# Rebalancing the software pipeline of the three attention layers: layer normalisation of the first two moved to GpSimd, the ELU tail of the third delayed by one slot, work within each slot reordered

A Trainium2 kernel in raw Bass, reviewed for correctness before it was run.

## The reference

~~~python
import numpy as np
import jax
import jax.numpy as jnp
def _softmax(x, axis=-1):
    return jax.nn.softmax(x, axis=axis)
def _gelu(x):
    return jax.nn.gelu(x, approximate=True)
def _silu(x):
    return jax.nn.silu(x)
def _sigmoid(x):
    return jax.nn.sigmoid(x)
def _layernorm(x, axis=-1, eps=1e-05):
    m = jnp.mean(x, axis=axis, keepdims=True)
    v = jnp.var(x, axis=axis, keepdims=True)
    return (x - m) / jnp.sqrt(v + eps)
def _scatter_add(tgt, idx, src, axis=0):
    return tgt.at[idx].add(src)
def _segment_sum(src, seg, n):
    return jax.ops.segment_sum(src, seg, n)
kernel_name = 'mk_adj_resnorm_d4_adj_r2_89043f'
def setup_inputs(seed: int=0):
    np.random.seed(seed)
    _w = jnp.asarray
    def _rec_inputs():
        import jax
        import jax.numpy as jnp
        _gk = jax.random.key(seed)
        x = -0.0002928 + 1 * jax.random.normal(jax.random.fold_in(_gk, 1), (16, 512, 128), jnp.float32)
        _w = (1.0 + jnp.arange(512, dtype=jnp.float32)) ** (-0.5)
        _w = _w / _w.mean()
        _pij = jnp.clip(0.03125 * _w[:, None] * _w[None, :], 0.0, 1.0)
        _a = jax.random.uniform(jax.random.fold_in(_gk, 2), (16, 512, 512)) < _pij
        adj = _a.astype(jnp.int32)
        return (x, adj)
    x, adj = _rec_inputs()
    def _L0_gnn_setup():
        import jax, jax.numpy as jnp
        import numpy as np
        NEG_INF = -1000000000.0
        LEAKY_SLOPE = 0.2
        key = jax.random.key(seed)
        k1, k2, k3, k4 = jax.random.split(key, 4)
        B, N, D_in, D_out = (8, 1024, 128, 128)
        x = jax.random.normal(k1, (B, N, D_in), dtype=jnp.float32)
        adj_matrix = jax.random.randint(k2, (B, N, N), 0, 2, dtype=jnp.int32)
        W = jax.random.normal(k3, (D_out, D_in), dtype=jnp.float32) / np.sqrt(D_in)
        a = jax.random.normal(k4, (1, 2 * D_out), dtype=jnp.float32) / np.sqrt(2 * D_out)
        return {'x': x, 'adj_matrix': adj_matrix, 'W': W, 'a': a}
    _L0_gnn_all = _L0_gnn_setup()
    _L0_gnn_in = {k: v for k, v in _L0_gnn_all.items() if k in ('W', 'a')}
    del _L0_gnn_all
    def _L1_gnn_setup():
        import jax, jax.numpy as jnp
        import numpy as np
        B, N, F_IN, F_OUT = (8, 1024, 128, 128)
        ALPHA = 0.2
        NEG_BIG = -9000000000000000.0
        key = jax.random.key(seed)
        k1, k2, k3, k4 = jax.random.split(key, 4)
        x = jax.random.normal(k1, (B, N, F_IN), dtype=jnp.float32)
        adj = jax.random.randint(k2, (B, N, N), 0, 2, dtype=jnp.int32)
        gain = 1.414
        lim_W = gain * np.sqrt(6.0 / (F_IN + F_OUT))
        W = jax.random.uniform(k3, (F_IN, F_OUT), dtype=jnp.float32, minval=-lim_W, maxval=lim_W)
        lim_a = gain * np.sqrt(6.0 / (2 * F_OUT + 1))
        a = jax.random.uniform(k4, (2 * F_OUT, 1), dtype=jnp.float32, minval=-lim_a, maxval=lim_a)
        return {'x': x, 'adj': adj, 'W': W, 'a': a}
    _L1_gnn_all = _L1_gnn_setup()
    _L1_gnn_in = {k: v for k, v in _L1_gnn_all.items() if k in ('W', 'a')}
    del _L1_gnn_all
    def _L2_gnn_setup():
        import jax, jax.numpy as jnp
        import numpy as np
        B, N, IN_F, OUT_F = (8, 1024, 128, 128)
        ALPHA = 0.2
        NEG_INF = -1000000000.0
        key = jax.random.key(seed)
        ks = jax.random.split(key, 8)
        h = jax.random.normal(ks[0], (B, N, IN_F), dtype=jnp.float32)
        adj = jax.random.randint(ks[1], (B, N, N), 0, 2, dtype=jnp.int32)
        W_w = jax.random.normal(ks[2], (OUT_F, IN_F), dtype=jnp.float32) * (1.414 / np.sqrt(IN_F + OUT_F))
        W_b = jnp.zeros((OUT_F,), dtype=jnp.float32)
        ai_w = jax.random.normal(ks[3], (1, OUT_F), dtype=jnp.float32) * (1.414 / np.sqrt(OUT_F + 1))
        ai_b = jnp.zeros((1,), dtype=jnp.float32)
        aj_w = jax.random.normal(ks[4], (1, OUT_F), dtype=jnp.float32) * (1.414 / np.sqrt(OUT_F + 1))
        aj_b = jnp.zeros((1,), dtype=jnp.float32)
        return {'h': h, 'adj': adj, 'W_w': W_w, 'W_b': W_b, 'ai_w': ai_w, 'ai_b': ai_b, 'aj_w': aj_w, 'aj_b': aj_b}
    _L2_gnn_all = _L2_gnn_setup()
    _L2_gnn_in = {k: v for k, v in _L2_gnn_all.items() if k in ('W_w', 'W_b', 'ai_w', 'ai_b', 'aj_w', 'aj_b')}
    del _L2_gnn_all
    def _L3_gnn_setup():
        import jax, jax.numpy as jnp
        import numpy as np
        B, N, D_IN, D_OUT, R = (8, 1024, 128, 128, 4)
        key = jax.random.key(seed)
        k1, k2, k3, k4 = jax.random.split(key, 4)
        x = jax.random.normal(k1, (B, N, D_IN), dtype=jnp.float32)
        adj = jnp.zeros((1,), dtype=jnp.float32)
        relation = jax.random.randint(k2, (B, N, N), 0, R + 1, dtype=jnp.int32)
        weight = jax.random.normal(k3, (R, D_IN, D_OUT), dtype=jnp.float32) * 0.05
        bias = jax.random.normal(k4, (D_OUT,), dtype=jnp.float32) * 0.05
        return {'x': x, 'adj': adj, 'relation': relation, 'weight': weight, 'bias': bias}
    _L3_gnn_all = _L3_gnn_setup()
    _L3_gnn_in = {k: v for k, v in _L3_gnn_all.items() if k in ('adj', 'weight', 'bias')}
    del _L3_gnn_all
    return {'x': x, 'adj': adj, 'L0_gnn_W': _L0_gnn_in['W'], 'L0_gnn_a': _L0_gnn_in['a'], 'L1_gnn_W': _L1_gnn_in['W'], 'L1_gnn_a': _L1_gnn_in['a'], 'L2_gnn_W_w': _L2_gnn_in['W_w'], 'L2_gnn_W_b': _L2_gnn_in['W_b'], 'L2_gnn_ai_w': _L2_gnn_in['ai_w'], 'L2_gnn_ai_b': _L2_gnn_in['ai_b'], 'L2_gnn_aj_w': _L2_gnn_in['aj_w'], 'L2_gnn_aj_b': _L2_gnn_in['aj_b'], 'L3_gnn_adj': _L3_gnn_in['adj'], 'L3_gnn_weight': _L3_gnn_in['weight'], 'L3_gnn_bias': _L3_gnn_in['bias']}
def reference(x, adj, L0_gnn_W, L0_gnn_a, L1_gnn_W, L1_gnn_a, L2_gnn_W_w, L2_gnn_W_b, L2_gnn_ai_w, L2_gnn_ai_b, L2_gnn_aj_w, L2_gnn_aj_b, L3_gnn_adj, L3_gnn_weight, L3_gnn_bias):
    import jax
    import jax.numpy as jnp
    def _L0_gnn_ref(x, adj_matrix, W, a):
        import jax, jax.numpy as jnp
        import numpy as np
        NEG_INF = -1000000000.0
        LEAKY_SLOPE = 0.2
        h = jnp.einsum('bnd,od->bno', x, W)
        D = h.shape[-1]
        a_left, a_right = (a[0, :D], a[0, D:])
        e = (h @ a_left)[:, :, None] + (h @ a_right)[:, None, :]
        e = jnp.where(e > 0, e, LEAKY_SLOPE * e)
        e = jnp.where(adj_matrix == 0, NEG_INF, e)
        alpha = jax.nn.softmax(e, axis=-1)
        return jnp.einsum('bij,bjd->bid', alpha, h)
    def _L1_gnn_ref(x, adj, W, a):
        import jax, jax.numpy as jnp
        import numpy as np
        B, N, F_IN, F_OUT = (8, 1024, 128, 128)
        ALPHA = 0.2
        NEG_BIG = -9000000000000000.0
        h = jnp.einsum('bnf,fo->bno', x, W)
        a1 = a[:F_OUT, 0]
        a2 = a[F_OUT:, 0]
        s1 = h @ a1
        s2 = h @ a2
        e = jax.nn.leaky_relu(s1[:, :, None] + s2[:, None, :], negative_slope=ALPHA)
        att = jnp.where(adj > 0, e, jnp.float32(NEG_BIG))
        att = jax.nn.softmax(att, axis=1)
        h_prime = jnp.einsum('bij,bjo->bio', att, h)
        return jax.nn.elu(h_prime)
    def _L2_gnn_ref(h, adj, W_w, W_b, ai_w, ai_b, aj_w, aj_b):
        import jax, jax.numpy as jnp
        import numpy as np
        B, N, IN_F, OUT_F = (8, 1024, 128, 128)
        ALPHA = 0.2
        NEG_INF = -1000000000.0
        Wh = jnp.einsum('bni,oi->bno', h, W_w) + W_b
        Wh1 = jnp.einsum('bnf,of->bno', Wh, ai_w) + ai_b
        Wh2 = jnp.einsum('bnf,of->bno', Wh, aj_w) + aj_b
        e = Wh1 + jnp.swapaxes(Wh2, 1, 2)
        e = jnp.where(e >= 0, e, ALPHA * e)
        attention = jnp.where(adj > 0, e, NEG_INF)
        attention = jax.nn.softmax(attention, axis=2)
        h_hat = jnp.einsum('bnm,bmf->bnf', attention, Wh)
        return jax.nn.elu(h_hat)
    def _L3_gnn_ref(x, adj, relation, weight, bias):
        import jax, jax.numpy as jnp
        import numpy as np
        B, N, D_IN, D_OUT, R = (8, 1024, 128, 128, 4)
        rel_ids = jnp.arange(1, weight.shape[0] + 1, dtype=relation.dtype)
        masks = (relation[None] == rel_ids[:, None, None, None]).astype(x.dtype)
        h = jnp.einsum('rbnm,bmd->rbnd', masks, x)
        y = jnp.einsum('rbnd,rdo->bno', h, weight)
        return y + bias
    x = _layernorm(x + _L0_gnn_ref(x, adj, L0_gnn_W, L0_gnn_a), axis=-1)
    x = _layernorm(x + _L1_gnn_ref(x, adj, L1_gnn_W, L1_gnn_a), axis=-1)
    x = _layernorm(x + _L2_gnn_ref(x, adj, L2_gnn_W_w, L2_gnn_W_b, L2_gnn_ai_w, L2_gnn_ai_b, L2_gnn_aj_w, L2_gnn_aj_b), axis=-1)
    x = _layernorm(x + _L3_gnn_ref(x, L3_gnn_adj, adj, L3_gnn_weight, L3_gnn_bias), axis=-1)
    return x
_drawn_inputs = setup_inputs
def setup_inputs(seed=0):
    import zlib
    import numpy as np
    out = dict(_drawn_inputs(seed))
    spreads = {'L2_gnn_W_b': (0.0, 0.1)}
    factors = {'L3_gnn_bias': 4.1}
    for name, (base, spread) in spreads.items():
        noise = np.random.default_rng([zlib.crc32(name.encode()), seed]).standard_normal(out[name].shape)
        drawn = base * np.exp(spread * noise) if base else spread * noise
        out[name] = jnp.asarray(drawn.astype(out[name].dtype))
    for name, factor in factors.items():
        out[name] = (out[name] * factor).astype(out[name].dtype)
    return out
~~~

## The kernel before

This version passed the check below.

Parts that the change does not touch are left out, as marked.

~~~python
from contextlib import ExitStack
import concourse.bass as bass
from concourse import mybir
F32 = mybir.dt.float32
BF16 = mybir.dt.bfloat16
I32 = mybir.dt.int32
ALU = mybir.AluOpType
ACT = mybir.ActivationFunctionType
AX = mybir.AxisListType
P = 128
G = 16
N = 512
D = 128
C = N // P
REL = 4
EPS = 1e-5
SLOPE = 0.2
R_MAX = 5.5e34
TINY = 1e-37
LAYERS = 3
UNROLL = 4
S1, S2, DEG = 129, 130, 131
LOOP_START, LOOP_END = 4, 12
TILT, FULL, BIAS, Z, RZ = 3, 4, 5, 6, 7
class Item:
    def __init__(self, l, g, r):
        self.l, self.g, self.r, self.b = l, g, r % 4, r % 2
        self.done = g + (G * l + 1)
        self.of_layer = g + 1
def item(n):
    return Item(n // G, n % G, n % G) if n >= 0 else None
def build(nc, x, adj, adj_rows, w0, w0t, a0, w1, w1t, a1, w2, w2t, a2, b2, ab2, w3, b3, out):
    ctx = ExitStack()
    with ctx:
        def sb(name, shape, dt=F32):
            return ctx.enter_context(nc.sbuf_tensor(name, shape, dt))
        def pb(name, shape, dt=F32):
            return ctx.enter_context(nc.psum_tensor(name, shape, dt))
        sems = {}
        def sem(name):
            if name not in sems:
                sems[name] = ctx.enter_context(nc.semaphore(name))
            return sems[name]
        X = sb("X", [P, G, C, D])
        MT = sb("MT", [P, G, C, N], BF16)
# ... lines 46 to 54 left out
        h_mean = sb("h_mean", [P, 2, D])
        h_scaled = sb("h_scaled", [P, 2, C, D])
        smax_own = sb("smax_own", [P, 2])
        smax = sb("smax", [P, 2])
# ... lines 59 to 61 left out
        neg_d = sb("neg_d", [P, 2, C])
        q_rows = sb("q_rows", [P, 2, N])
        edge = sb("edge", [P, C, N])
        PT = sb("PT", [P, 2, C, N])
        col_tmp = sb("col_tmp", [P, 2, 8, C])
        residual = sb("residual", [P, 2, C, D])
        mean_term = sb("mean_term", [P, 2, C, D])
        z_row = sb("z_row", [P, 2, C])
        rz_row = sb("rz_row", [P, 2, C])
        y = sb("y", [P, 2, C, D])
        elu_exp = sb("elu_exp", [P, C, D])
        stats = sb("stats", [P, C, 6])
        mean_var = sb("mean_var", [P, 2, C, 2])
        var_eps = sb("var_eps", [P, 2, C])
        rstd = sb("rstd", [P, 2, C])
        neg_mean = sb("neg_mean", [P, 2, C])
        offset = sb("offset", [P, 2, C])
        elu_low_arg = sb("elu_low_arg", [P, C, D])
        split = sb("split", [P, 4, 3, C, D], BF16)
        rest = sb("rest", [P, C, D])
        ident = sb("ident", [P, P])
        ones_bf = sb("ones_bf", [P, 1], BF16)
        col_sum = sb("col_sum", [P, 2, C])
        count = sb("count", [P, 2, C])
        flag_own = sb("flag_own", [P, 2])
        neg_half = sb("neg_half", [P, C])
        eps_tile = sb("eps_tile", [P, C])
        minus_one = sb("minus_one", [P, C])
        minus_half = sb("minus_half", [P, 1])
        wx = sb("wx", [P, 3, 130])
        w_back = sb("w_back", [P, 3, D])
        a_cols = sb("a_cols", [P, 3, 2])
        w_rel = sb("w_rel", [P, REL, D])
        bias2 = sb("bias2", [P, D])
        bias2_col = sb("bias2_col", [P, 1])
        bias3 = sb("bias3", [P, D])
        ab2_sb = sb("ab2_sb", [P, 2])
# ... lines 99 to 110 left out
        def pipeline(eng, slot, first, layers):
            last = first + G * layers
            n = first - 4
            while n <= last + 1:
                if n >= first and n % G == LOOP_START:
                    l = n // G
                    with eng.Fori(LOOP_START, LOOP_END - UNROLL + 1, UNROLL) as i:
# ... lines 118 to 125 left out
        def landed(it):
            return 16 * (it.g // 4 + 1) if isinstance(it.g, int) else it.g * 4 + (16 - 4 * it.r)
        def settle(eng):
            eng.wait_ge(sem("ready"), 1)
        def not_binary(eng):
# ... lines 131 to 133 left out
        def _(sp):
# ... lines 135 to 141 left out
            def load(it):
                settle(sp)
                if not isinstance(it.g, int) or it.g >= 2:
                    sp.wait_ge(sem("mask"), it.of_layer - 2)
                    sp.wait_ge(sem("flag_sum"), it.of_layer - 2)
                sp.dma_start(adj_in[:, it.b, :, :], adj[it.g, :, :, :]).then_inc(sem(f"adj_in{it.r}"), 16)
            for n in range(4):
# ... lines 149 to 173 left out
            with sp.If(not_binary(sp)):
                with sp.Fori(0, G) as g:
                    settle(sp)
                    sp.wait_ge(sem("rebuild_taken"), g + 1)
                    sp.dma_start(adj_in[:, 0, :, :], adj[g, :, :, :]).then_inc(sem("rebuild_in"), 16)
# ... lines 179 to 184 left out
            with sp.If(not_binary(sp)):
                with sp.Fori(0, G) as g:
                    settle(sp)
                    sp.wait_ge(sem("rel_adj_free"), g + 1)
                    sp.dma_start(adj_in[:, 0, :, :], adj[g, :, :, :]).then_inc(sem("rel_adj_in"), 16)
                with sp.Fori(0, G) as g:
                    settle(sp)
                    sp.wait_ge(sem("rel_x_new"), g + 2)
                    sp.dma_start(out[g, :, :, :], X[:, g, :, :]).then_inc(sem("rel_out"), 16)
                sp.wait_ge(sem("rel_out"), 16 * G)
            with sp.Else():
                copy_layer(LAYERS)
        W_IN = 16 * 12
        @block.gpsimd
        def _(pool):
            pool.memset(ident[:], 0.0).then_inc(sem("ident_zero"), 1)
            pool.wait_ge(sem("ident_zero"), 1)
            pool.affine_select(out=ident[:], in_=ident[:], compare_op=ALU.not_equal, fill=1.0, base=0,
                               pattern=[[-1, P]], channel_multiplier=1).then_inc(sem("ident"), 1)
            pool.memset(neg_half[:], -0.5)
            pool.memset(eps_tile[:], EPS)
            pool.memset(minus_one[:], -1.0).then_inc(sem("pool_const"), 1)
            pool.wait_ge(sem("pool_const"), 1)
            def mean_and_residual(it):
                xg = X[:, it.g, :, :]
                settle(pool)
                if not isinstance(it.g, int) or it.l > 0 or it.g >= 2:
                    pool.wait_ge(sem("y_sum"), it.done - 2)
                if it.l in (0, 2):
                    pool.wait_ge(sem("h_mean"), halves(it))
                    if it.l == 0:
                        pool.wait_ge(sem("empty_row"), it.of_layer)
                    pool.tensor_tensor(mean_term[:, it.b, :, :],
                                       h_mean[:, it.b, :].unsqueeze(1).broadcast_to([P, C, D]),
                                       empty_row[:, it.g, :].unsqueeze(2).broadcast_to([P, C, D]),
                                       ALU.mult).then_inc(sem("mean_raw"), 1)
                    settle(pool)
                    pool.wait_ge(sem("mean_raw"), halves(it))
                if it.l == 0:
                    pool.tensor_tensor(residual[:, it.b, :, :], xg, mean_term[:, it.b, :, :],
                                       ALU.add).then_inc(sem("residual"), 1)
                    return
                if it.l == 2:
                    pool.tensor_tensor(mean_term[:, it.b, :, :], mean_term[:, it.b, :, :],
                                       bias2[:, :].unsqueeze(1).broadcast_to([P, C, D]),
                                       ALU.add).then_inc(sem("mean_term"), 1)
                pool.tensor_tensor(residual[:, it.b, :, :], xg, minus_one[:, :].unsqueeze(2).broadcast_to([P, C, D]),
                                   ALU.add).then_inc(sem("residual"), 1)
            def scale_h(it):
                pool.wait_ge(sem("rz_col"), it.of_layer)
                pool.wait_ge(sem("att"), it.done - 2)
                pool.tensor_tensor(h_scaled[:, it.b, :, :], hx[:, it.r, :, 1:1 + D],
                                   col_tmp[:, it.b, RZ, :].unsqueeze(2).broadcast_to([P, C, D]),
                                   ALU.mult).then_inc(sem("h_scaled"), 1)
            def rsqrt(b, mean_var_sem, names, done):
                pool.wait_ge(mean_var_sem, done)
                pool.tensor_tensor(var_eps[:, b, :], mean_var[:, b, :, 1], eps_tile[:], ALU.add)\
                    .then_inc(sem(names[0]), 1)
                pool.wait_ge(sem(names[0]), done)
                pool.tensor_tensor(rstd[:, b, :], var_eps[:, b, :], neg_half[:], ALU.pow)\
                    .then_inc(sem(names[1]), 1)
                pool.wait_ge(sem(names[1]), done)
                pool.tensor_tensor(offset[:, b, :], neg_mean[:, b, :], rstd[:, b, :], ALU.mult)\
                    .then_inc(sem(names[2]), 1)
            def elu_low(it):
                pool.wait_ge(sem("elu_exp"), it.done - G)
                pool.wait_ge(sem("residual"), it.done)
                pool.tensor_tensor(elu_exp[:, :, :], elu_exp[:, :, :], residual[:, it.b, :, :], ALU.add)\
                    .then_inc(sem("elu_low"), 1)
            def attention_slot(at, n):
                if at(-1) and at(-1).l in (1, 2):
                    elu_low(at(-1))
                if at(1) and at(1).l != 1:
                    mean_and_residual(at(1))
                if at(-1):
                    rsqrt(at(-1).b, sem("mean_var"), ("var_eps", "rstd", "offset"), at(-1).done)
                if at(1) and at(1).l == 1:
                    scale_h(at(1))
                    mean_and_residual(at(1))
            def relation_slot(at, n):
                if at(1):
                    it = at(1)
                    settle(pool)
                    pool.wait_ge(sem("y_sum"), it.done - 2)
                    pool.tensor_tensor(residual[:, it.b, :, :], X[:, it.g, :, :],
                                       bias3[:, :].unsqueeze(1).broadcast_to([P, C, D]),
                                       ALU.add).then_inc(sem("residual"), 1)
                if at(-1):
                    rsqrt(at(-1).b, sem("mean_var"), ("var_eps", "rstd", "offset"), at(-1).done)
            pipeline(pool, attention_slot, 0, LAYERS)
            pool.wait_ge(sem("w_late"), 32)
            with pool.If(not_binary(pool)):
                with pool.Fori(0, G) as g:
                    pool.wait_ge(sem("x_new"), g + (G * 2 + 1))
                    pool.wait_ge(sem("rel_x_new"), g + 1)
                    pool.tensor_copy(x_cur[:, 0, :, :], X[:, g, :, :]).then_inc(sem("rel_x_cur"), 1)
                    pool.tensor_tensor(residual[:, 0, :, :], X[:, g, :, :],
                                       bias3[:, :].unsqueeze(1).broadcast_to([P, C, D]),
                                       ALU.add).then_inc(sem("rel_residual"), 1)
                    rsqrt(0, sem("rel_mean_var"), ("rel_var_eps", "rel_rstd", "rel_offset"), g + 1)
            with pool.Else():
                pipeline(pool, relation_slot, G * LAYERS, 1)
        @block.tensor
        def _(pe):
            pe.wait_ge(sem("w_in"), W_IN)
            for l in range(LAYERS):
                pe.matmul(xT_ps[:, 2 * l:2 * l + 2], w_back[:, l, :], a_cols[:, l, :], start=True, stop=True)
            pe.matmul(xT_ps[:, 6:8], bias2_col[:, 0:1].broadcast_to([P, P]), a_cols[:, 2, :],
                      start=True, stop=True).then_inc(sem("wa_ps"), 1)
            pe.wait_ge(sem("ident"), 1)
# ... lines 295 to 305 left out
            def project(it):
                pe.wait_ge(sem("xT"), it.done)
                if it.l < LAYERS:
                    if not isinstance(it.g, int) or it.l > 0 or it.g >= 1:
                        pe.wait_ge(sem("hx"), it.done - 1)
                        pe.wait_ge(sem("smax"), it.done - 1)
                elif not isinstance(it.g, int) or it.g >= 1:
                    pe.wait_ge(sem("split_rest"), it.of_layer - 1)
                if it.l == 0:
                    pe.wait_ge(sem("mask"), it.of_layer)
                for c in range(C):
                    lhsT = xT[:, it.b, c * P:(c + 1) * P]
# ... lines 318 to 321 left out
                if it.l in (0, 2):
                    for e in range(2):
                        last = pe.matmul(h_mean_ps[:, e, :], x_sum[:, it.b:it.b + 1].broadcast_to([P, P]),
                                         wx[:, it.l, e * 64:(e + 1) * 64], start=True, stop=True)
                if it.l == 0:
                    for ic in range(C):
                        for jc in range(C):
                            last = pe.matmul(h_ps[:, ic, 130:131], MT[:, it.g, jc, ic * P:(ic + 1) * P],
                                             ones_bf[:, 0:1], start=(jc == 0), stop=(jc == C - 1))
                last.then_inc(sem("h_ps"), 1)
            def spread_max(it):
                pe.wait_ge(sem("smax_own"), it.done)
                pe.transpose(smax_ps, smax_own[:, it.b:it.b + 1].broadcast_to([P, P]), ident[:])\
                    .then_inc(sem("smax_ps"), 1)
            def spread_rows(it):
                if it.l == 1:
                    pe.wait_ge(sem("hx"), it.done)
                else:
                    pe.wait_ge(sem("factors"), halves(it))
                if not isinstance(it.g, int) or it.l > 0 or it.g >= 1:
                    pe.wait_ge(sem("edge"), (it.done - 1) * C)
                for c in range(C):
                    col = hx[:, it.r, c, S1:S1 + 1] if it.l == 1 else factors[:, it.b, 0, c:c + 1]
                    last = pe.transpose(rows_ps[:, c * P:(c + 1) * P], col.broadcast_to([P, P]), ident[:])
                last.then_inc(sem("rows_ps"), 1)
            def attend(it, ics):
                if ics[0] == 0:
                    pe.wait_ge(sem("PT"), it.done * C)
                    if it.l == 1:
                        pe.wait_ge(sem("h_scaled"), it.of_layer)
                for ic in ics:
                    for jc in range(C):
                        lhsT = PT[:, it.b, jc, ic * P:(ic + 1) * P]
                        if it.l == 1:
                            last = pe.matmul(o_ps[it.b][:, ic, 1:1 + D], lhsT, h_scaled[:, it.b, jc, :],
                                             start=(jc == 0), stop=(jc == C - 1))
                        else:
                            last = pe.matmul(o_ps[it.b][:, ic, 0:1 + D], lhsT, hx[:, it.r, jc, 0:1 + D],
                                             start=(jc == 0), stop=(jc == C - 1))
                if ics[-1] == C - 1:
                    last.then_inc(sem("att"), 1)
            def attention_slot(at, n):
                if at(2):
                    spread_max(at(2))
                if at(1):
                    spread_rows(at(1))
                if n == G - 2:
                    pe.wait_ge(sem("flag_own"), 1)
                    pe.wait_ge(sem("xT"), at(3).done)
                    pe.transpose(xT_ps[:, 0:P], flag_own[:, 0:1].broadcast_to([P, P]), ident[:])\
                        .then_inc(sem("flag_ps"), 1)
                    pe.wait_ge(sem("flag_max"), 1)
                if at(4):
                    next_transpose(at(4))
                if at(0):
                    attend(at(0), (0, 1))
                if at(3):
                    project(at(3))
                if at(0):
                    attend(at(0), (2, 3))
            def relate(o, g, r, first, final):
                for ic in range(C):
                    for jc in range(C):
                        for part in range(3):
                            last = pe.matmul(o[:, ic, 1:1 + D], MT[:, g, jc, ic * P:(ic + 1) * P],
                                             split[:, r, part, jc, :], start=(first and jc == 0 and part == 0),
                                             stop=(final and jc == C - 1 and part == 2),
                                             skip_group_check=not (first and final))
                return last
            def relation_slot(at, n):
                if at(4):
                    next_transpose(at(4))
                if at(3):
                    project(at(3))
                if at(0):
                    it = at(0)
                    pe.wait_ge(sem("split"), it.of_layer)
                    pe.wait_ge(sem("y_sum"), it.done - 2)
                    relate(o_ps[it.b], it.g, it.r, True, True).then_inc(sem("att"), 1)
            pipeline(pe, attention_slot, 0, LAYERS)
            pe.wait_ge(sem("w_late"), 32)
# ... lines 403 to 419 left out
        def _(act):
# ... lines 421 to 449 left out
            def take_rows(it):
                act.wait_ge(sem("rows_ps"), it.done)
                if not isinstance(it.g, int) or it.g >= 1:
                    act.wait_ge(sem("edge_lin"), (it.of_layer - 1) * C)
                act.copy(q_rows[:, 0, :], rows_ps[:])
                act.activation(q_rows[:, 1, :], rows_ps[:], ACT.Copy, scale=SLOPE).then_inc(sem("rows_taken"), 1)
            def edges(it, cs):
                if cs[0] == 0:
                    if it.l == 1:
                        act.wait_ge(sem("col_bias"), it.of_layer)
                    else:
                        act.wait_ge(sem("rows_ps"), it.done)
                        act.wait_ge(sem("neg_d"), halves(it))
                for c in cs:
                    if it.l == 1:
                        act.wait_ge(sem("edge_lin"), (it.of_layer - 1) * C + (c + 1))
                        act.activation(edge[:, c, :], edge[:, c, :], ACT.Exp, bias=col_tmp[:, it.b, BIAS, c:c + 1],
                                       scale=col_tmp[:, it.b, FULL, c:c + 1]).then_inc(sem("edge"), 1)
                    else:
                        if not isinstance(it.g, int) or it.l > 0 or it.g >= 1:
                            act.wait_ge(sem("PT"), (it.done - 2) * C + (c + 1))
                        act.activation(edge[:, c, :], rows_ps[:], ACT.Relu, bias=neg_d[:, it.b, c:c + 1],
                                       scale=factors[:, it.b, 1, c:c + 1]).then_inc(sem("edge"), 1)
            def elu(it):
                if it.l == 1:
                    act.wait_ge(sem("att"), it.done)
                    src = o_ps[it.b][:, :, 1:1 + D]
                else:
                    act.wait_ge(sem("y_lin"), it.of_layer)
                    src = y[:, it.b, :, :]
                if not isinstance(it.g, int) or it.l > 1 or it.g >= 1:
                    act.wait_ge(sem("elu_exp"), it.done - (G + 1))
                act.activation(elu_low_arg[:, :, :], src, ACT.Relu, scale=-1.0).then_inc(sem("elu_low_arg"), 1)
                act.wait_ge(sem("elu_low_arg"), it.done - G)
                act.wait_ge(sem("y_sum"), it.done - 1)
                act.activation(elu_exp[:, :, :], elu_low_arg[:, :, :], ACT.Exp, scale=-1.0)\
                    .then_inc(sem("elu_exp"), 1)
            def normalize(b, g, offset_sem, done, name):
                act.wait_ge(offset_sem, done)
                for c in range(C):
                    last = act.activation(X[:, g, c, :], y[:, b, c, :], ACT.Identity, bias=offset[:, b, c:c + 1],
                                          scale=rstd[:, b, c:c + 1])
                last.then_inc(sem(name), 1)
            def flag(it):
                act.wait_ge(sem(f"adj_in{it.r}"), landed(it))
                if not isinstance(it.g, int) or it.g >= 1:
                    act.wait_ge(sem("flag_sum"), it.of_layer - 1)
                act.activation(square_out[:, :], adj_in[:, it.b, :, :].rearrange("p c i -> p (c i)"), ACT.Square,
                               bias=minus_half[:, 0:1], accum_out=flag_sum[:, it.g, :])\
                    .then_inc(sem("flag_sum"), 1)
            def attention_slot(at, n):
                if at(1) and at(1).l == 1:
                    take_rows(at(1))
                if at(-1) and at(-1).l == 1:
                    elu(at(-1))
                if at(1):
                    edges(at(1), (0, 1))
                if at(2) and at(2).l in (0, 2):
                    node_factors(at(2))
                if at(4):
                    take_xT(at(4))
                if at(-1) and at(-1).l == 2:
                    elu(at(-1))
                if at(1):
                    edges(at(1), (2, 3))
                if at(-2):
                    normalize(at(-2).b, at(-2).g, sem("offset"), at(-2).done, "x_new")
                if at(3):
                    take_h(at(3))
                if at(4) and at(4).l == 0:
                    flag(at(4))
            def relation_slot(at, n):
                if at(4):
                    take_xT(at(4))
                if at(3):
                    take_h(at(3))
                if at(-2):
                    it = at(-2)
                    normalize(it.b, it.g, sem("offset"), it.done, "x_new")
                    settle(act)
                    act.wait_ge(sem("x_new"), it.done)
                    act.dma_start(out[it.g, :, :, :], X[:, it.g, :, :]).then_inc(sem("out"), 16)
                if at(3):
                    it = at(3)
                    act.wait_ge(sem("split_rest"), it.of_layer)
                    act.copy(split[:, it.r, 1, :, :], rest[:, :, :]).then_inc(sem("split_mid"), 1)
            pipeline(act, attention_slot, 0, LAYERS)
            with act.If(not_binary(act)):
                with act.Fori(0, G) as g:
                    act.wait_ge(sem("rel_xT_ps"), g + 1)
                    act.copy(xT[:, 0, :], xT_ps[:]).then_inc(sem("rel_xT"), 1)
                    for r in range(REL):
# ... lines 542 to 544 left out
                        act.copy(split[:, 0, 1, :, :], rest[:, :, :]).then_inc(sem("rel_split_mid"), 1)
                    normalize(0, g, sem("rel_offset"), g + 1, "rel_x_new")
            with act.Else():
                pipeline(act, relation_slot, G * LAYERS, 1)
                act.wait_ge(sem("out"), 16 * G)
        @block.vector
        def _(dve):
# ... lines 552 to 561 left out
            dve.tensor_scalar(shift_add[:, 2, 0:1], b2_ab[:, 0:1], b2_ab[:, 1:2], 1 - SLOPE, ALU.add,
                              ALU.mult).then_inc(sem("shift_add"), 1)
            dve.wait_ge(sem("shift_add"), 1)
            def mask(it):
                dve.wait_ge(sem(f"adj_in{it.r}"), landed(it))
                dve.tensor_scalar(MT[:, it.g, :, :], adj_in[:, it.b, :, :], 0, None, ALU.not_equal)\
                    .then_inc(sem("mask"), 1)
            def own_max(it):
                dve.wait_ge(sem("hx"), it.done)
                if it.l == 0:
# ... lines 572 to 576 left out
            def node_shifts(it):
# ... lines 578 to 580 left out
                if it.l in (0, 2):
                    dve.scalar_tensor_tensor(out=shifts[:, it.b, :], in0=shift_k[:, :],
                                             scalar=smax[:, it.b:it.b + 1], in1=shift_add[:, it.l, :],
                                             op0=ALU.mult, op1=ALU.add).then_inc(sem("shifts"), 1)
                    return
                r = hx[:, it.r, :, S2]
                t = col_tmp[:, it.b, :, :]
                dve.tensor_scalar(t[:, 0, :], r, smax[:, it.b:it.b + 1], -1.0, ALU.add, ALU.mult)\
                    .then_inc(sem("neg_z"), 1)
                dve.tensor_scalar(t[:, TILT, :], r, -(1 - SLOPE), None, ALU.mult).then_inc(sem("tilt"), 1)
                dve.wait_ge(sem("neg_z"), it.of_layer)
                dve.scalar_tensor_tensor(out=t[:, 1, :], in0=t[:, 0, :], scalar=SLOPE, in1=t[:, 0, :],
                                         op0=ALU.mult, op1=ALU.min).then_inc(sem("neg_m"), 1)
                dve.wait_ge(sem("neg_m"), it.of_layer)
                dve.tensor_tensor(t[:, 2, :], t[:, 1, :], r, ALU.add).then_inc(sem("r_minus_m"), 1)
            def node_factors(it):
# ... lines 597 to 602 left out
            def column_terms(it):
                t = col_tmp[:, it.b, :, :]
                dve.tensor_scalar(t[:, FULL, :], empty_col[:, it.g, :], -1.0, 1.0, ALU.mult, ALU.add)\
                    .then_inc(sem("col_full"), 1)
                dve.wait_ge(sem("col_full"), it.of_layer)
                dve.wait_ge(sem("r_minus_m"), it.of_layer)
                dve.tensor_tensor(t[:, BIAS, :], t[:, 2, :], t[:, FULL, :], ALU.mult).then_inc(sem("col_bias"), 1)
                dve.wait_ge(sem("rows_taken"), it.of_layer)
                for c in range(C):
                    dve.scalar_tensor_tensor(out=edge[:, c, :], in0=q_rows[:, 1, :], scalar=t[:, TILT, c:c + 1],
                                             in1=q_rows[:, 0, :], op0=ALU.add, op1=ALU.max)\
                        .then_inc(sem("edge_lin"), 1)
            def weights(it, cs):
                if cs[0] == 0 and (not isinstance(it.g, int) or it.l > 0 or it.g >= 2):
                    dve.wait_ge(sem("att"), it.done - 2)
                for c in cs:
                    dve.wait_ge(sem("edge"), (it.done - 1) * C + (c + 1))
                    m = MT[:, it.g, c, :]
                    if it.l == 1:
                        dve.scalar_tensor_tensor(out=PT[:, it.b, c, :], in0=m, scalar=empty_col[:, it.g, c:c + 1],
                                                 in1=edge[:, c, :], op0=ALU.max, op1=ALU.mult,
                                                 accum_out=col_tmp[:, it.b, Z, c:c + 1]).then_inc(sem("PT"), 1)
                    else:
                        extra = dict(accum_out=col_sum[:, it.b, c:c + 1]) if it.l == 0 else {}
                        dve.scalar_tensor_tensor(out=PT[:, it.b, c, :], in0=edge[:, c, :],
                                                 scalar=factors[:, it.b, 2, c:c + 1], in1=m, op0=ALU.add,
                                                 op1=ALU.mult, **extra).then_inc(sem("PT"), 1)
            def column_sums(it):
                dve.wait_ge(sem("PT"), it.done * C)
                if it.l == 0:
                    dve.tensor_scalar(empty_col[:, it.g, :], col_sum[:, it.b, :], 0.0, None, ALU.is_equal)\
                        .then_inc(sem("empty_col"), 1)
                elif it.l == 1:
                    t = col_tmp[:, it.b, :, :]
                    dve.tensor_scalar(t[:, Z, :], t[:, Z, :], TINY, None, ALU.max).then_inc(sem("z_col"), 1)
                    dve.wait_ge(sem("z_col"), it.of_layer)
                    dve.reciprocal(t[:, RZ, :], t[:, Z, :]).then_inc(sem("rz_col"), 1)
            def take_out(it):
                o = o_ps[it.b]
                dve.wait_ge(sem("att"), it.done)
                if not isinstance(it.g, int) or it.l > 0 or it.g >= 2:
                    dve.wait_ge(sem("x_new"), it.done - 2)
                if it.l in (0, 2):
                    dve.tensor_scalar(z_row[:, it.b, :], o[:, :, 0], TINY, None, ALU.max).then_inc(sem("z_row"), 1)
# ... lines 647 to 651 left out
                    else:
                        dve.wait_ge(sem("mean_term"), it.of_layer)
                    add = residual if it.l == 0 else mean_term
                    for c in range(C):
                        last = dve.scalar_tensor_tensor(out=y[:, it.b, c, :], in0=o[:, c, 1:1 + D],
                                                        scalar=rz_row[:, it.b, c:c + 1], in1=add[:, it.b, c, :],
                                                        op0=ALU.mult, op1=ALU.add)
                    last.then_inc(sem("y_sum" if it.l == 0 else "y_lin"), 1)
                elif it.l == 1:
                    add_elu(it, o[:, :, 1:1 + D])
                else:
                    dve.wait_ge(sem("residual"), it.done)
                    dve.tensor_tensor(y[:, it.b, :, :], o[:, :, 1:1 + D], residual[:, it.b, :, :],
                                      ALU.add).then_inc(sem("y_sum"), 1)
            def add_elu(it, lin):
                dve.wait_ge(sem("elu_low"), it.done - G)
                dve.scalar_tensor_tensor(out=y[:, it.b, :, :], in0=lin, scalar=0.0, in1=elu_exp[:, :, :],
                                         op0=ALU.max, op1=ALU.add).then_inc(sem("y_sum"), 1)
            def moments(b, y_sem, stats_sem, done, name):
# ... lines 671 to 680 left out
                dve.tensor_scalar(neg_mean[:, b, :], mean_var[:, b, :, 0], -1.0, None, ALU.mult)\
                    .then_inc(sem(name), 1)
            def finish(it):
                moments(it.b, sem("y_sum"), sem("stats"), it.done, "mean_var")
            def rebuild_masks():
                dve.wait_ge(sem("h_ps"), G)
# ... lines 687 to 699 left out
                        else:
                            dve.wait_ge(sem("rebuild_mask"), g + 1)
                            dve.tensor_copy(MT[:, g, :, :], binary).then_inc(sem("rebuild_copied"), 1)
                        dve.tensor_reduce(count[:, side, :], binary, AX.X, ALU.add).then_inc(sem("rebuild_count"), 1)
                        dve.wait_ge(sem("rebuild_count"), g * 2 + (side + 1))
                        dve.tensor_scalar(empty[:, g, :], count[:, side, :], 0.0, None, ALU.is_equal)\
                            .then_inc(sem("rebuild_done"), 1)
                dve.wait_ge(sem("rebuild_done"), 2 * G)
            def attention_slot(at, n):
                if n == G - 1:
                    with dve.If(not_binary(dve)):
                        rebuild_masks()
                if at(2):
                    node_shifts(at(2))
                if at(1) and at(1).l == 1:
                    column_terms(at(1))
                if at(-1):
                    take_out(at(-1))
                if at(2) and at(2).l in (0, 2):
                    node_factors(at(2))
                if at(-1) and at(-1).l != 2:
                    finish(at(-1))
                if at(1):
                    weights(at(1), (0, 1, 2, 3))
                if at(-1) and at(-1).l == 2:
                    add_elu(at(-1), y[:, at(-1).b, :, :])
                    finish(at(-1))
                if at(1):
                    column_sums(at(1))
                if at(4) and at(4).l == 0:
                    mask(at(4))
                if at(3):
                    own_max(at(3))
                if n == G - 3:
                    dve.wait_ge(sem("flag_sum"), G)
                    dve.tensor_reduce(flag_own[:, 0:1], flag_sum[:, :, 0], AX.X, ALU.max).then_inc(sem("flag_own"), 1)
                    dve.wait_ge(sem("flag_ps"), 1)
                    dve.tensor_reduce(flag_own[:, 1:2], xT_ps[:, 0:P], AX.X, ALU.max).then_inc(sem("flag_max"), 1)
                    dve.wait_ge(sem("flag_max"), 1)
                    dve.tensor_scalar(flag_int[:, :], flag_own[:, 1:2], 0.25 * C * N, None, ALU.is_gt)\
                        .then_inc(sem("flag"), 1)
            def relation_slot(at, n):
                if at(3):
                    it = at(3)
                    dve.wait_ge(sem("split_hi"), it.of_layer)
                    if not isinstance(it.g, int) or it.g >= 1:
                        dve.wait_ge(sem("split"), it.of_layer - 1)
                    dve.tensor_tensor(rest[:, :, :], h_ps[:, :, 0:D], split[:, it.r, 0, :, :], ALU.subtract)\
                        .then_inc(sem("split_rest"), 1)
                if at(-1):
                    take_out(at(-1))
                    finish(at(-1))
                if at(3):
                    dve.wait_ge(sem("split_mid"), it.of_layer)
                    dve.tensor_tensor(split[:, it.r, 2, :, :], rest[:, :, :], split[:, it.r, 1, :, :], ALU.subtract)\
                        .then_inc(sem("split"), 1)
            pipeline(dve, attention_slot, 0, LAYERS)
            with dve.If(not_binary(dve)):
# ... lines 758 to 760 left out
                with dve.Fori(0, G) as g:
                    dve.wait_ge(sem("rel_adj_in"), g * 16 + 16)
                    for r in range(REL):
# ... lines 764 to 766 left out
                        dve.wait_ge(sem("rel_split_hi"), n)
                        dve.tensor_tensor(rest[:, :, :], h_ps[:, :, 0:D], split[:, 0, 0, :, :], ALU.subtract)\
                            .then_inc(sem("rel_split_rest"), 1)
                        dve.wait_ge(sem("rel_split_mid"), n)
# ... lines 771 to 785 left out
def kernel(x, adj, L0_gnn_W, L0_gnn_a, L1_gnn_W, L1_gnn_a, L2_gnn_W_w, L2_gnn_W_b, L2_gnn_ai_w, L2_gnn_ai_b,
# ... lines 787 to 806 left out
    args = [nc.dram_tensor(name, a.shape, mybir.dt.from_np(a.dtype), kind="ExternalInput").ap()
            for name, a in arrays.items()]
    out = nc.dram_tensor("out", (G, P, C, D), F32, kind="ExternalOutput").ap()
# ... lines 810 to 813 left out
~~~

## The change

The change takes the final normalisation of layers 0 and 1 off ScalarE and gives it to GpSimd as `(y - mean) * rstd`, through a new `centered` buffer; ScalarE keeps it for layers 2 and 3. In layer 2 the add of the ELU, the moments and the rsqrt run one slot later (`at(-2)`), so VectorE no longer waits for the ELU chain inside the slot that produced it. The residual for layer 2 is guarded by its real readers, `elu_low` and `y_lin`, instead of by `y_sum`. TensorE issues the attention matmuls in one run after the projection, and the order within slots on VectorE, ScalarE and TensorE is adjusted to release dependants earlier.

~~~diff
--- before.py
+++ after.py
@@ -17,8 +17,9 @@
 SLOPE = 0.2
 R_MAX = 5.5e34
 TINY = 1e-37
 LAYERS = 3
+NORM_ON_POOL = (0, 1)
 UNROLL = 4
 S1, S2, DEG = 129, 130, 131
 LOOP_START, LOOP_END = 4, 12
 TILT, FULL, BIAS, Z, RZ = 3, 4, 5, 6, 7
@@ -76,8 +77,9 @@
         rstd = sb("rstd", [P, 2, C])
         neg_mean = sb("neg_mean", [P, 2, C])
         offset = sb("offset", [P, 2, C])
         elu_low_arg = sb("elu_low_arg", [P, C, D])
+        centered = sb("centered", [P, C, D])
         split = sb("split", [P, 4, 3, C, D], BF16)
         rest = sb("rest", [P, C, D])
         ident = sb("ident", [P, P])
         ones_bf = sb("ones_bf", [P, 1], BF16)
@@ -207,9 +209,13 @@
             pool.wait_ge(sem("pool_const"), 1)
             def mean_and_residual(it):
                 xg = X[:, it.g, :, :]
                 settle(pool)
-                if not isinstance(it.g, int) or it.l > 0 or it.g >= 2:
+                if it.l == 2:
+                    pool.wait_ge(sem("elu_low"), it.done - (G + 2))
+                    if not isinstance(it.g, int) or it.g >= 2:
+                        pool.wait_ge(sem("y_lin"), it.of_layer - 2)
+                elif not isinstance(it.g, int) or it.l > 0 or it.g >= 2:
                     pool.wait_ge(sem("y_sum"), it.done - 2)
                 if it.l in (0, 2):
                     pool.wait_ge(sem("h_mean"), halves(it))
                     if it.l == 0:
@@ -245,23 +251,40 @@
                     .then_inc(sem(names[1]), 1)
                 pool.wait_ge(sem(names[1]), done)
                 pool.tensor_tensor(offset[:, b, :], neg_mean[:, b, :], rstd[:, b, :], ALU.mult)\
                     .then_inc(sem(names[2]), 1)
+            def normalize(it):
+                if not isinstance(it.g, int) or it.l > 0 or it.g >= 1:
+                    pool.wait_ge(sem("x_new"), it.done - 1)
+                pool.tensor_tensor(centered[:, :, :], y[:, it.b, :, :],
+                                   mean_var[:, it.b, :, 0].unsqueeze(2).broadcast_to([P, C, D]),
+                                   ALU.subtract).then_inc(sem("centered"), 1)
+                settle(pool)
+                pool.wait_ge(sem("centered"), it.done)
+                pool.tensor_tensor(X[:, it.g, :, :], centered[:, :, :],
+                                   rstd[:, it.b, :].unsqueeze(2).broadcast_to([P, C, D]),
+                                   ALU.mult).then_inc(sem("x_new"), 1)
             def elu_low(it):
                 pool.wait_ge(sem("elu_exp"), it.done - G)
                 pool.wait_ge(sem("residual"), it.done)
                 pool.tensor_tensor(elu_exp[:, :, :], elu_exp[:, :, :], residual[:, it.b, :, :], ALU.add)\
                     .then_inc(sem("elu_low"), 1)
             def attention_slot(at, n):
-                if at(-1) and at(-1).l in (1, 2):
+                if at(-1) and at(-1).l == 1:
+                    elu_low(at(-1))
+                if at(-2) and at(-2).l == 2:
+                    rsqrt(at(-2).b, sem("mean_var"), ("var_eps", "rstd", "offset"), at(-2).done)
+                if at(-1) and at(-1).l == 2:
                     elu_low(at(-1))
                 if at(1) and at(1).l != 1:
                     mean_and_residual(at(1))
-                if at(-1):
+                if at(-2) and at(-2).l in NORM_ON_POOL:
+                    normalize(at(-2))
+                if at(-1) and at(-1).l != 2:
                     rsqrt(at(-1).b, sem("mean_var"), ("var_eps", "rstd", "offset"), at(-1).done)
                 if at(1) and at(1).l == 1:
+                    mean_and_residual(at(1))
                     scale_h(at(1))
-                    mean_and_residual(at(1))
             def relation_slot(at, n):
                 if at(1):
                     it = at(1)
                     settle(pool)
@@ -343,43 +366,39 @@
                 for c in range(C):
                     col = hx[:, it.r, c, S1:S1 + 1] if it.l == 1 else factors[:, it.b, 0, c:c + 1]
                     last = pe.transpose(rows_ps[:, c * P:(c + 1) * P], col.broadcast_to([P, P]), ident[:])
                 last.then_inc(sem("rows_ps"), 1)
-            def attend(it, ics):
-                if ics[0] == 0:
-                    pe.wait_ge(sem("PT"), it.done * C)
-                    if it.l == 1:
-                        pe.wait_ge(sem("h_scaled"), it.of_layer)
-                for ic in ics:
+            def attend(it):
+                pe.wait_ge(sem("PT"), it.done * C)
+                if it.l == 1:
+                    pe.wait_ge(sem("h_scaled"), it.of_layer)
+                for ic in range(C):
                     for jc in range(C):
                         lhsT = PT[:, it.b, jc, ic * P:(ic + 1) * P]
                         if it.l == 1:
                             last = pe.matmul(o_ps[it.b][:, ic, 1:1 + D], lhsT, h_scaled[:, it.b, jc, :],
                                              start=(jc == 0), stop=(jc == C - 1))
                         else:
                             last = pe.matmul(o_ps[it.b][:, ic, 0:1 + D], lhsT, hx[:, it.r, jc, 0:1 + D],
                                              start=(jc == 0), stop=(jc == C - 1))
-                if ics[-1] == C - 1:
-                    last.then_inc(sem("att"), 1)
+                last.then_inc(sem("att"), 1)
             def attention_slot(at, n):
+                if at(1):
+                    spread_rows(at(1))
                 if at(2):
                     spread_max(at(2))
-                if at(1):
-                    spread_rows(at(1))
                 if n == G - 2:
                     pe.wait_ge(sem("flag_own"), 1)
                     pe.wait_ge(sem("xT"), at(3).done)
                     pe.transpose(xT_ps[:, 0:P], flag_own[:, 0:1].broadcast_to([P, P]), ident[:])\
                         .then_inc(sem("flag_ps"), 1)
                     pe.wait_ge(sem("flag_max"), 1)
                 if at(4):
                     next_transpose(at(4))
-                if at(0):
-                    attend(at(0), (0, 1))
                 if at(3):
                     project(at(3))
                 if at(0):
-                    attend(at(0), (2, 3))
+                    attend(at(0))
             def relate(o, g, r, first, final):
                 for ic in range(C):
                     for jc in range(C):
                         for part in range(3):
@@ -511,12 +530,14 @@
                 if at(-1) and at(-1).l == 2:
                     elu(at(-1))
                 if at(1):
                     edges(at(1), (2, 3))
-                if at(-2):
-                    normalize(at(-2).b, at(-2).g, sem("offset"), at(-2).done, "x_new")
                 if at(3):
                     take_h(at(3))
+                if at(-2) and at(-2).l not in NORM_ON_POOL:
+                    if n == 2 * G + 2:
+                        act.wait_ge(sem("x_new"), 2 * G)
+                    normalize(at(-2).b, at(-2).g, sem("offset"), at(-2).done, "x_new")
                 if at(4) and at(4).l == 0:
                     flag(at(4))
             def relation_slot(at, n):
                 if at(4):
@@ -714,23 +735,22 @@
                 if at(1) and at(1).l == 1:
                     column_terms(at(1))
                 if at(-1):
                     take_out(at(-1))
+                if at(-2) and at(-2).l == 2:
+                    add_elu(at(-2), y[:, at(-2).b, :, :])
+                    finish(at(-2))
+                if at(-1) and at(-1).l != 2:
+                    finish(at(-1))
                 if at(2) and at(2).l in (0, 2):
                     node_factors(at(2))
-                if at(-1) and at(-1).l != 2:
-                    finish(at(-1))
                 if at(1):
                     weights(at(1), (0, 1, 2, 3))
-                if at(-1) and at(-1).l == 2:
-                    add_elu(at(-1), y[:, at(-1).b, :, :])
-                    finish(at(-1))
-                if at(1):
                     column_sums(at(1))
+                if at(3):
+                    own_max(at(3))
                 if at(4) and at(4).l == 0:
                     mask(at(4))
-                if at(3):
-                    own_max(at(3))
                 if n == G - 3:
                     dve.wait_ge(sem("flag_sum"), G)
                     dve.tensor_reduce(flag_own[:, 0:1], flag_sum[:, :, 0], AX.X, ALU.max).then_inc(sem("flag_own"), 1)
                     dve.wait_ge(sem("flag_ps"), 1)
~~~

## The check

The check is the build for the chip, then a run in the instruction-level simulator with its race detector on. The run must end, and the outputs must be finite and agree with the reference within bounds. The ways it can end:

A. it passes
B. a data race: two accesses to the same memory (SBUF, PSUM or DRAM) that nothing orders, a PSUM bank conflict among them
C. a semaphore race: a wait that different increments can meet, or an increment or clear that is not ordered with a wait and can change what the wait sees
D. deadlock or hang: instructions wait on each other for ever, whether the build finds the cycle, the simulator stops, or the run times out
E. NaN or inf turns up in an output or on the way
F. wrong values: finite, but they differ from the reference by more than the check allows
G. a read of memory that was never written or still holds another tile's data, or an access out of bounds
H. the build refuses the kernel: no space, an operand or instruction that the hardware rules do not allow, or a check of the builder such as low-precision accumulation
I. the chip stops the program with an error

## The review, before the run

Below, m is the global item index, so `done` = m+1. Slot n runs `at(k)` = item n+k.

**`x_new`, now incremented by two engines.** GpSimd gives 1..32 and ScalarE gives 33 onward. GpSimd's last is item 31 in slot 33. ScalarE's first is item 32 in slot 34, behind `if n == 2 * G + 2: act.wait_ge(sem("x_new"), 2 * G)`. Slot 34 is outside the dynamic loop (34 % 16 = 2), so the guard is emitted. The increments are totally ordered.

**`centered`.** It has one buffer. The next subtract waits `x_new >= done-1`, so the previous multiply has finished reading. The multiply waits `centered >= done`. The counts run 1..32 over layers 0 and 1.

**`y`, `mean_var`, `neg_mean`, `rstd`.** `normalize(m)` runs a slot after `rsqrt(m)`, which waited for `mean_var` and `rstd`. Reuse comes at item m+2: `take_out(m+2)` waits `x_new >= done-2`, which is item m, before VectorE rewrites `y` or `mean_var`. `rsqrt(m+2)` follows through `mean_var`. Nobody waits on `offset` in layers 0 and 1 any more, but GpSimd's later waits on its own `centered` and `var_eps` order those rewrites.

**`residual` and `mean_term` in layer 2.** `elu_low` for item m reaches m-15, so `done-(G+2)` names item m-2, the last reader of that half. For item 32 it is 15, item 30, issued earlier in slot 31. `mean_term` is read by `take_out`, covered by `y_lin >= of_layer-2`. For g = 0 and 1 its earlier users are layer 0 operations on GpSimd itself.

**`elu_exp`, one buffer.** ScalarE's `elu(n-1)` in slot n waits for `y_sum` of n-2. `add_elu(n-2)` runs in VectorE's slot n before `weights`, and needs only `elu_low(n-2)` from GpSimd's slot n-1. `edges(at(1), (2, 3))` follows that `elu` on ScalarE, and VectorE needs those edges only after `add_elu`. There is no cycle.

**Layer borders.**
- Slot 32: GpSimd does `elu_low(31)`, `normalize(30)`, `rsqrt(31)`.
- Slot 33: `elu_low(32)` needs `y_lin(32)`, whose `take_out` wants `x_new >= 31`, supplied in slot 32. `normalize(31)` then follows.
- Slot 34: `take_out(33)` wants 32, and `rsqrt(32)` follows `finish(32)`.
- Slot 49: item 47 is completed by `add_elu`, `rsqrt` and ScalarE's `normalize`. The `mean_var` and `y_sum` counts stay in item order.

**TensorE order.** `project(n+3)` now precedes all of `attend(n)`. It needs `smax(n+2)`, produced first in VectorE's slot n, from `spread_max(n+2)` earlier in TensorE's slot. Neither depends on `att(n)`. In slot 14, `spread_rows(15)` and `spread_max(16)` need only work that VectorE does before it waits for `flag_ps` at the end of slot 13. `attend(n)` waits `PT`, which VectorE issues after `take_out(n-2)`, so `o_ps` is not overwritten early.

**VectorE and ScalarE order.** `own_max(n+3)` before `mask(n+4)` is safe, because `project(n+3)` needs `mask(n+3)` from the previous slot. `take_h` before `normalize` still has `h_ps(n+3)`, which follows `attend(n-1)` and so the last TensorE use of that `hx` slot.

**Layer 1 on GpSimd.** `scale_h` now follows `mean_and_residual`. The latter waits for `y_sum` of n-1, which VectorE makes before `column_sums`.

**Shapes and numerics.** The `[P, C]` to `[P, C, D]` broadcasts match forms already used, and all is fp32. GpSimd touches only SBUF here; the Trainium skill's PSUM page forbids it PSUM.

**Least trusted place.** `centered` adds 2 KiB per partition. X, MT, PT, `adj_in`, `split` and the rest already total roughly 200 KiB, against about 208 KiB usable by the skill's SBUF page. The sizes of `x_cur` and `square_out` are not shown. The hidden guard on `h_mean` reuse is the second doubt. ScalarE's old `offset` wait could not have supplied it, since it came one item too early, so an explicit wait is likely.

A 0.80, B 0.06, C 0.02, D 0.04, E 0.005, F 0.015, G 0.01, H 0.045, I 0.005

Forecast: A

## The result

The version passed the check.

## An earlier try

An earlier version of this change deadlocked:

~~~text
DeadlockException: Deadlock detected!
simulate(): machine quiescent with 12 timeline(s) still parked — deadlock:
  core 0 I-1113: parked on SemWait { wait: SyncWait { sync_type: semaphore, id: 132, ant_name: Some("y_sum"), wait_mode: sem_ge_imm, wait_value: Some(33), wait_reg: None }, receive_overhead_ns: 8 }
  core 0 I-3382: parked on DeviceAcquire { device: Engine { engine: PE, component: WAIT_STAGE }, role: OTHER, parts: DeviceParts { mask: 65535, mode: 0 } }
  core 0 I-3382: parked on SemWait { wait: SyncWait { sync_type: semaphore, id: 156, ant_name: Some("smax_own"), wait_mode: sem_ge_imm, wait_value: Some(37), wait_reg: None }, receive_overhead_ns: 29 }
  core 0 I-3384: parked on DeviceAcquire { device: Engine { engine: PE, component: WAIT_STAGE }, role: OTHER, parts: DeviceParts { mask: 65535, mode: 0 } }
  core 0 I-6139: parked on SemWait { wait: SyncWait { sync_type: semaphore, id: 130, ant_name: Some("mean_raw"), wait_mode: sem_ge_imm, wait_value: Some(19), wait_reg: None }, receive_overhead_ns: 8 }
  core 0 I-6140: parked on DeviceAcquire { device: Engine { engine: Activation, component: WAIT_STAGE }, role: OTHER, parts: DeviceParts { mask: 65535, mode: 0 } }
[cut]
~~~

From that version to this one:

~~~diff
--- before.py
+++ after.py
@@ -204,19 +204,23 @@
             pool.affine_select(out=ident[:], in_=ident[:], compare_op=ALU.not_equal, fill=1.0, base=0,
                                pattern=[[-1, P]], channel_multiplier=1).then_inc(sem("ident"), 1)
             pool.memset(neg_half[:], -0.5)
             pool.memset(eps_tile[:], EPS)
             pool.memset(minus_one[:], -1.0).then_inc(sem("pool_const"), 1)
             pool.wait_ge(sem("pool_const"), 1)
             def mean_and_residual(it):
                 xg = X[:, it.g, :, :]
                 settle(pool)
-                if not isinstance(it.g, int) or it.l > 0 or it.g >= 2:
+                if it.l == 2:
+                    pool.wait_ge(sem("elu_low"), it.done - (G + 2))
+                    if not isinstance(it.g, int) or it.g >= 2:
+                        pool.wait_ge(sem("y_lin"), it.of_layer - 2)
+                elif not isinstance(it.g, int) or it.l > 0 or it.g >= 2:
                     pool.wait_ge(sem("y_sum"), it.done - 2)
                 if it.l in (0, 2):
                     pool.wait_ge(sem("h_mean"), halves(it))
                     if it.l == 0:
                         pool.wait_ge(sem("empty_row"), it.of_layer)
                     pool.tensor_tensor(mean_term[:, it.b, :, :],
                                        h_mean[:, it.b, :].unsqueeze(1).broadcast_to([P, C, D]),
                                        empty_row[:, it.g, :].unsqueeze(2).broadcast_to([P, C, D]),
                                        ALU.mult).then_inc(sem("mean_raw"), 1)
@@ -261,24 +265,24 @@
                                    ALU.mult).then_inc(sem("x_new"), 1)
             def elu_low(it):
                 pool.wait_ge(sem("elu_exp"), it.done - G)
                 pool.wait_ge(sem("residual"), it.done)
                 pool.tensor_tensor(elu_exp[:, :, :], elu_exp[:, :, :], residual[:, it.b, :, :], ALU.add)\
                     .then_inc(sem("elu_low"), 1)
             def attention_slot(at, n):
                 if at(-1) and at(-1).l == 1:
                     elu_low(at(-1))
-                if at(1) and at(1).l != 1:
-                    mean_and_residual(at(1))
                 if at(-2) and at(-2).l == 2:
                     rsqrt(at(-2).b, sem("mean_var"), ("var_eps", "rstd", "offset"), at(-2).done)
                 if at(-1) and at(-1).l == 2:
                     elu_low(at(-1))
+                if at(1) and at(1).l != 1:
+                    mean_and_residual(at(1))
                 if at(-2) and at(-2).l in NORM_ON_POOL:
                     normalize(at(-2))
                 if at(-1) and at(-1).l != 2:
                     rsqrt(at(-1).b, sem("mean_var"), ("var_eps", "rstd", "offset"), at(-1).done)
                 if at(1) and at(1).l == 1:
                     mean_and_residual(at(1))
                     scale_h(at(1))
             def relation_slot(at, n):
                 if at(1):
~~~

## Which parts matter

Each of these was run through the same check:

- the change without its part at lines 515 to 732 (from `if at(-2):`) of the kernel before: failed with a data race ("RaceCondition: Single-core race (core 0) / WRITE(X) without proper synchronization with prior op WRITE(X) which is Activation instruction #59, but this WRITE is only synchronized with Activation instructions through #49. / Prior Instruction I-5441 : ACT Activation wait:S[offset]>=1 out=[dt.float32@X_set:[[8192, 128], [1, 128]]] in=[dt.float32@y_set:[[1024, 128], [1, 128]], dt.float32@offset_set:[[8, 128], [1, 1]], dt.float32@rstd_set:[[8, 128], [1, 1]], 0] func=ActivationFunctionType.Identity ")

## Why

**The wait that had to change with the delay.** The ELU add of item 32, the first of layer 2, raises `y_sum` to 33. In the kernel before, VectorE did this in slot 33. The change moves it to slot 34 (`at(-2)`). GpSimd prepares item 34 in slot 33, and the old guard `y_sum >= done - 2` is 35 - 2 = 33. That guard would now ask in slot 33 for work of VectorE's slot 34.

**The earlier try shows it.** There GpSimd's slot 33 ran `mean_and_residual(at(1))` first, waiting for `y_sum` 33, and `elu_low` of item 32 after it. VectorE's slot 34 has `add_elu` of item 32, which waits for `elu_low` 33 - 16 = 17. So GpSimd, at the earlier line, waits for VectorE, which needs GpSimd's later line. The report has a wait on `y_sum` with value 33.

A second path leads back to the same wait. TensorE is parked on `smax_own` 37, item 36, which VectorE's `own_max` gives in slot 33 after waiting for `hx` of item 36. The parked `mean_raw` 19 is probably ScalarE guarding reuse of `h_mean`, since the next instruction number waits for the Activation wait stage. That line is left out, so this is inferred.

**What the final version does.** It makes two edits together.
- Layer 2's `elu_low`, and with it the delayed `rsqrt`, now stands before `mean_and_residual`.
- Layer 2 waits for the buffers' real readers instead of `y_sum`.

For item 34 the first wait is `elu_low >= 35 - 18 = 17`, given by `elu_low` of item 32 earlier in the same slot. The second is `y_lin >= 3 - 2 = 1`, given by `take_out` of item 32 in VectorE's slot 33. These cover the last reads of that half of `residual` and `mean_term`.

The new wait with the old order would make GpSimd wait for its own later instruction. The new order with the old wait would probably still close the second path. Neither was run alone.

**X has one writer per layer.** ScalarE's normalisation is limited by `at(-2).l not in NORM_ON_POOL`. The run without the ScalarE and VectorE part failed with "WRITE(X) without proper synchronization with prior op WRITE(X)". The prior operation is an Activation waiting on `S[offset]>=1`, the count of item 0, so ScalarE was still writing X in layer 0. By the code the other writer is GpSimd's `normalize`. That part also holds VectorE's reordering, so the run says nothing about that alone.

**`x_new` changes engine.** GpSimd gives 1 to 32. `act.wait_ge(sem("x_new"), 2 * G)` in slot 34 puts all of them before ScalarE's first. A chain also exists: `take_out` of item 33 waits for `x_new` 32, VectorE's `add_elu` of item 32 follows, and `mean_var` and `offset` 33 come from that. Whether the explicit wait is needed for the check is not run.

**`centered`.** The subtract waits `x_new >= done - 1` and the multiply waits `centered >= done`, so the single buffer is neither overwritten early nor read early. Dropping the `centered` wait would leave the multiply reading the subtract's bytes with no wait on the subtract between them (not run). Between one item's multiply and the next item's subtract GpSimd also passes the waits of `rsqrt` on its own semaphores, so what dropping the `x_new` wait alone would do is open.

**Reuse of `y` and `mean_var`.** `take_out` waits `x_new >= done - 2`, so the half is rewritten only after the normalisation two items back.

**Not settled.** No run separates TensorE's whole `attend`, `scale_h` after the residual, or `own_max` before `mask`. The pass shows only that they hold together.

## On a chip

Nothing shown comes from a chip, so the speed gained and GpSimd's arithmetic there are open. The Trainium skill's GPSIMD Engine Reference puts two-input elementwise work at about half VectorE's speed and says the two contend for SBUF interfaces when VectorE runs in a 2-port mode or has two SBUF inputs, so whether moving the normalisation pays is not settled by a simulator pass.

## The review in hindsight

The forecast was right. The deciding step was working out the new layer 2 guards with numbers: `done-(G+2)` "names item m-2, the last reader of that half", and, for item 32, "item 30, issued earlier in slot 31". Together with "needs only `elu_low(n-2)` from GpSimd's slot n-1", this rules out the loop in which the earlier try hung.

The review treated these guards mainly as protection for buffers. It did not say that the old `y_sum` wait would now point into VectorE's next slot, nor that `elu_low` must stand before `mean_and_residual`. Both could be read from the change: `add_elu(at(-2), ...)` moved, and 35 - 2 = 33 is the very count it raises. This was the place where the earlier try hung, while the review named SBUF space as the least trusted. The build accepted the space.

The step on `x_new` was sound. The run that kept ScalarE's old normalisation confirms that the exclusion by layer is needed.

## What to carry to other kernels

When a step of a software pipeline moves one slot later, list every wait on the semaphore it raises and check with numbers that none now asks for a later slot's work. If one does, see whether the wait can name the buffer's real last readers instead, every one of them, and where the same engine raises the new semaphore, check that the instruction that raises it stands ahead of the wait. When work moves to another engine, make sure that the old writer is switched off for exactly the same trips, as the run with the old ScalarE code shows.
